# Attention-mask construction moved from the scalar engine to the vector engine, with a new PSUM bank timetable and shorter edge-count matmul groups

A Trainium2 kernel in raw Bass, reviewed for correctness before it was run.

## The reference

~~~python
import numpy as np
import jax
import jax.numpy as jnp
def _softmax(x, axis=-1):
    return jax.nn.softmax(x, axis=axis)
def _gelu(x):
    return jax.nn.gelu(x, approximate=True)
def _silu(x):
    return jax.nn.silu(x)
def _sigmoid(x):
    return jax.nn.sigmoid(x)
def _layernorm(x, axis=-1, eps=1e-05):
    m = jnp.mean(x, axis=axis, keepdims=True)
    v = jnp.var(x, axis=axis, keepdims=True)
    return (x - m) / jnp.sqrt(v + eps)
def _scatter_add(tgt, idx, src, axis=0):
    return tgt.at[idx].add(src)
def _segment_sum(src, seg, n):
    return jax.ops.segment_sum(src, seg, n)
kernel_name = 'mk_adj_preln_d2_adj_r2_ecfc8c'
def setup_inputs(seed: int=0):
    np.random.seed(seed)
    _w = jnp.asarray
    def _rec_inputs():
        import jax
        import jax.numpy as jnp
        _gk = jax.random.key(seed)
        x = -0.0005146 + 1 * jax.random.normal(jax.random.fold_in(_gk, 1), (8, 1024, 128), jnp.float32)
        _a = jax.random.bernoulli(jax.random.fold_in(_gk, 2), 0.0078125, (8, 1024, 1024))
        adj = _a.astype(jnp.int32)
        return (x, adj)
    x, adj = _rec_inputs()
    def _L0_gnn_setup():
        import jax, jax.numpy as jnp
        import numpy as np
        B, N, C, OUT, S = (4, 1024, 128, 128, 25)
        DENSITY = 0.008
        key = jax.random.key(seed)
        kA, kX, kW = jax.random.split(key, 3)
        A = jax.random.bernoulli(kA, DENSITY, (B, N, N)).astype(jnp.int32)
        X = jax.random.normal(kX, (B, N, C), dtype=jnp.float32)
        W = jax.random.normal(kW, (2 * C, OUT), dtype=jnp.float32) * np.float32(1.0 / np.sqrt(2 * C))
        b = jnp.zeros((OUT,), dtype=jnp.float32)
        return {'A': A, 'X': X, 'W': W, 'b': b}
    _L0_gnn_all = _L0_gnn_setup()
    _L0_gnn_in = {k: v for k, v in _L0_gnn_all.items() if k in ('W', 'b')}
    del _L0_gnn_all
    def _L1_gnn_setup():
        import jax, jax.numpy as jnp
        import numpy as np
        DIM = 128
        HEADS = 8
        HEAD_DIM = DIM // HEADS
        DFF = 4 * DIM
        EPS = 1e-05
        def _layernorm(x, g, b):
            m = jnp.mean(x, axis=-1, keepdims=True)
            v = jnp.mean(jnp.square(x - m), axis=-1, keepdims=True)
            return (x - m) * jax.lax.rsqrt(v + EPS) * g + b
        key = jax.random.key(seed)
        ks = jax.random.split(key, 12)
        B, N = (8, 512)
        s = 1.0 / np.sqrt(DIM)
        x = jax.random.normal(ks[0], (B, N, DIM), dtype=jnp.float32)
        adj = jax.random.randint(ks[1], (B, N, N), 0, 2, dtype=jnp.int32)
        return {'x': x, 'adj': adj, 'Wqkv': jax.random.normal(ks[2], (3 * DIM, DIM), jnp.float32) * s, 'bqkv': jnp.zeros((3 * DIM,), jnp.float32), 'Wo': jax.random.normal(ks[3], (DIM, DIM), jnp.float32) * s, 'bo': jnp.zeros((DIM,), jnp.float32), 'ln1_g': jnp.ones((DIM,), jnp.float32), 'ln1_b': jnp.zeros((DIM,), jnp.float32), 'W1': jax.random.normal(ks[4], (DFF, DIM), jnp.float32) * s, 'b1': jnp.zeros((DFF,), jnp.float32), 'W2': jax.random.normal(ks[5], (DIM, DFF), jnp.float32) * (1.0 / np.sqrt(DFF)), 'b2': jnp.zeros((DIM,), jnp.float32), 'ln2_g': jnp.ones((DIM,), jnp.float32), 'ln2_b': jnp.zeros((DIM,), jnp.float32)}
    _L1_gnn_all = _L1_gnn_setup()
    _L1_gnn_in = {k: v for k, v in _L1_gnn_all.items() if k in ('Wqkv', 'bqkv', 'Wo', 'bo', 'ln1_g', 'ln1_b', 'W1', 'b1', 'W2', 'b2', 'ln2_g', 'ln2_b')}
    del _L1_gnn_all
    return {'x': x, 'adj': adj, 'L0_gnn_W': _L0_gnn_in['W'], 'L0_gnn_b': _L0_gnn_in['b'], 'L1_gnn_Wqkv': _L1_gnn_in['Wqkv'], 'L1_gnn_bqkv': _L1_gnn_in['bqkv'], 'L1_gnn_Wo': _L1_gnn_in['Wo'], 'L1_gnn_bo': _L1_gnn_in['bo'], 'L1_gnn_ln1_g': _L1_gnn_in['ln1_g'], 'L1_gnn_ln1_b': _L1_gnn_in['ln1_b'], 'L1_gnn_W1': _L1_gnn_in['W1'], 'L1_gnn_b1': _L1_gnn_in['b1'], 'L1_gnn_W2': _L1_gnn_in['W2'], 'L1_gnn_b2': _L1_gnn_in['b2'], 'L1_gnn_ln2_g': _L1_gnn_in['ln2_g'], 'L1_gnn_ln2_b': _L1_gnn_in['ln2_b']}
def reference(x, adj, L0_gnn_W, L0_gnn_b, L1_gnn_Wqkv, L1_gnn_bqkv, L1_gnn_Wo, L1_gnn_bo, L1_gnn_ln1_g, L1_gnn_ln1_b, L1_gnn_W1, L1_gnn_b1, L1_gnn_W2, L1_gnn_b2, L1_gnn_ln2_g, L1_gnn_ln2_b):
    import jax
    import jax.numpy as jnp
    def _L0_gnn_ref(A, X, W, b):
        import jax, jax.numpy as jnp
        import numpy as np
        B, N, C, OUT, S = (4, 1024, 128, 128, 25)
        DENSITY = 0.008
        mask = A != 0
        neg_inf = jnp.float32(-jnp.inf)
        pri = -jnp.arange(N, dtype=jnp.float32)
        scores = jnp.where(mask, pri, neg_inf)
        vals, idx = jax.lax.top_k(scores, S)
        valid = vals > neg_inf
        feats = jax.vmap(lambda x, i: x[i])(X, idx)
        feats = jnp.where(valid[..., None], feats, neg_inf)
        agg = feats.max(axis=2)
        degree = mask.sum(axis=-1)
        agg = jnp.where((degree <= S)[..., None], jnp.maximum(agg, 0.0), agg)
        h = jnp.concatenate([X, agg], axis=-1)
        out = jax.nn.relu(jnp.einsum('bnf,fo->bno', h, W) + b)
        return out
    def _L1_gnn_ref(x, adj, Wqkv, bqkv, Wo, bo, ln1_g, ln1_b, W1, b1, W2, b2, ln2_g, ln2_b):
        import jax, jax.numpy as jnp
        import numpy as np
        DIM = 128
        HEADS = 8
        HEAD_DIM = DIM // HEADS
        DFF = 4 * DIM
        EPS = 1e-05
        def _layernorm(x, g, b):
            m = jnp.mean(x, axis=-1, keepdims=True)
            v = jnp.mean(jnp.square(x - m), axis=-1, keepdims=True)
            return (x - m) * jax.lax.rsqrt(v + EPS) * g + b
        B, N, _ = x.shape
        eye = jnp.eye(N, dtype=bool)[None]
        allowed = (adj > 0) | (jnp.swapaxes(adj, 1, 2) > 0) | eye
        qkv = x @ Wqkv.T + bqkv
        q, k, v = jnp.split(qkv, 3, axis=-1)
        def heads(t):
            return t.reshape(B, N, HEADS, HEAD_DIM).transpose(0, 2, 1, 3)
        q, k, v = (heads(q), heads(k), heads(v))
        scale = 1.0 / np.sqrt(HEAD_DIM)
        scores = jnp.einsum('bhqd,bhkd->bhqk', q * scale, k)
        scores = jnp.where(allowed[:, None], scores, -jnp.inf)
        attn = jax.nn.softmax(scores, axis=-1)
        ctx = jnp.einsum('bhqk,bhkd->bhqd', attn, v)
        ctx = ctx.transpose(0, 2, 1, 3).reshape(B, N, DIM)
        attn_out = ctx @ Wo.T + bo
        x = _layernorm(x + attn_out, ln1_g, ln1_b)
        ff = jax.nn.relu(x @ W1.T + b1) @ W2.T + b2
        x = _layernorm(x + ff, ln2_g, ln2_b)
        return x
    h = jnp.maximum(_layernorm(x, axis=-1), 0.0)
    x = x + _L0_gnn_ref(adj, h, L0_gnn_W, L0_gnn_b)
    h = jnp.maximum(_layernorm(x, axis=-1), 0.0)
    x = x + _L1_gnn_ref(h, adj, L1_gnn_Wqkv, L1_gnn_bqkv, L1_gnn_Wo, L1_gnn_bo, L1_gnn_ln1_g, L1_gnn_ln1_b, L1_gnn_W1, L1_gnn_b1, L1_gnn_W2, L1_gnn_b2, L1_gnn_ln2_g, L1_gnn_ln2_b)
    return x
_drawn_inputs = setup_inputs
def setup_inputs(seed=0):
    import zlib
    import numpy as np
    out = dict(_drawn_inputs(seed))
    spreads = {'L0_gnn_b': (0.0, 0.1),
     'L1_gnn_bqkv': (0.0, 0.1),
     'L1_gnn_bo': (0.0, 0.1),
     'L1_gnn_ln1_g': (1.0, 0.2),
     'L1_gnn_ln1_b': (0.0, 0.1),
     'L1_gnn_b1': (0.0, 0.298),
     'L1_gnn_b2': (0.0, 0.1),
     'L1_gnn_ln2_g': (1.0, 0.2),
     'L1_gnn_ln2_b': (0.0, 0.1)}
    factors = {}
    for name, (base, spread) in spreads.items():
        noise = np.random.default_rng([zlib.crc32(name.encode()), seed]).standard_normal(out[name].shape)
        drawn = base * np.exp(spread * noise) if base else spread * noise
        out[name] = jnp.asarray(drawn.astype(out[name].dtype))
    for name, factor in factors.items():
        out[name] = (out[name] * factor).astype(out[name].dtype)
    return out
~~~

## The kernel before

This version passed the check below.

Parts that the change does not touch are left out, as marked.

~~~python
import concourse.bass as bass
from concourse import mybir
from contextlib import ExitStack
fp32 = mybir.dt.float32
bf16 = mybir.dt.bfloat16
fp16 = mybir.dt.float16
i32 = mybir.dt.int32
ALU = mybir.AluOpType
ACT = mybir.ActivationFunctionType
AX = mybir.AxisListType
B, N, C = 8, 1024, 128
P = 128
T = N // P
HALF = N // 2
TH = T // 2
S = 25
LW = 32
DEST, COUNT = 25, 26
HEADS, D = 8, 16
DFF = 4 * C
FC = DFF // P
EPS = 1e-5
SCALE = 1.0 / D ** 0.5
MASKED = -float(2 ** 100)
GROUP = 4
SPAN = P // GROUP
VW = D + 1
UNITS = 4
STEPS = UNITS * T
SAFE = 60.0 / SCALE
CHUNKS = 8
CW = N // CHUNKS
MAGIC = float(0x5F3759DF)
NA = 13
BASE = [16, 11, 10, 9, 8, 7, 6, 5]
CUTS = [[18, 20, S], [12, S], [11, S], [10, S], [9, S], [8, S], [7, S], [6, S]]
L0B, BO, B12, BV = range(4)
G2, B2R = range(2)
PROJECTIONS = [(0, 0, 0), (1, 0, 0), (1, 0, 1), (0, 1, 0), (1, 1, 0), (1, 1, 1), (0, 0, 1), (0, 1, 1)]
FAR_AT = {0: [(0, 0), (1, 1)], 1: [(2, 0)], 2: [(3, 1), (4, 0)], 4: [(5, 1)], 5: [(6, 2)], 6: [(7, 2)]}
NEAR_AT = {17: [(0, 2), (1, 0)], 20: [(2, 2)], 21: [(3, 2)], 23: [(4, 2)], 24: [(5, 2), (6, 0)], 25: [(7, 2)]}
HID_AT = {9: [(0, 0), (1, 1)], 10: [(2, 0), (3, 1)], 13: [(4, 1), (5, 2)], 14: [(6, 1), (7, 2)]}
FFN_AT = {11: (0, 0), 12: (0, 1), 15: (1, 0), 16: (1, 1)}
PROJ_AT = {26: [(0, 0), (1, 1)], 27: [(2, 0), (3, 1)], 28: [(4, 2), (5, 0)], 29: [(6, 1), (7, 2)]}
MASK_AT = {7: 0, 9: 1, 11: 2, 13: 3, 15: 4, 17: 5, 19: 6, 21: 7}
AGGS = 4
class Chain:
    def __init__(self, eng, sem):
        self.eng, self.sem, self.n = eng, sem, 0
    def step(self, ins):
        ins.then_inc(self.sem, 1)
        self.n += 1
    def settle(self):
        self.eng.wait_ge(self.sem, self.n)
    def link(self, ins):
        self.step(ins)
        self.settle()
def program(nc, x, adj, L0_W, L0_b, Wqkv, bqkv, Wo, bo, ln1_g, ln1_b, W1, b1, W2, b2, ln2_g, ln2_b, out):
    h_rows = nc.dram_tensor("h_rows", [B * (N + 1), C], fp32).ap()
    lists = [nc.dram_tensor("neighbour_lists%d" % k, [N, LW], i32).ap() for k in range(2)]
    pooled = [nc.dram_tensor("pooled_rows%d" % k, [N, C], fp32).ap() for k in range(2)]
    ctx = ExitStack()
    with ctx:
        def sb(name, shape, dt=fp32):
            return ctx.enter_context(nc.sbuf_tensor(name, shape, dt))
        def sem(name):
            return ctx.enter_context(nc.semaphore(name))
        identf = sb("identf", [P, P])
        identb = sb("identb", [P, P], bf16)
        negident = sb("negident", [P, P], bf16)
        before = sb("before", [P, P], bf16)
# ... lines 72 to 126 left out
        y2 = h2T[:, :].rearrange("p (t c) -> p t c", t=T)
        q_near = sb("q_near", [P, 2, HALF])
        q_far = sb("q_far", [P, 2, 2, HALF])
        k_g0 = sb("k_g0", [P, N])
        k_g1 = sb("k_g1", [P, 2, N])
# ... lines 132 to 152 left out
        sc = ctx.enter_context(nc.psum_tensor("sc", [P, 4, HALF], fp32))
        cb = ctx.enter_context(nc.psum_tensor("cb", [P, HALF], fp32))
        m = ctx.enter_context(nc.psum_tensor("m", [P, 3, HALF], fp32))
# ... lines 156 to 235 left out
        ADJ = [s_adj_in0, s_adj_in1]
        VA = [s_va_in0, s_va_in1]
        VA_LOADS = 16 * (2 * GROUP - 1)
        W_LOADS = 16 * (1 + 3 + 1 + FC + 1 + 2 + 5 + 2 * 2 * GROUP + FC + 2)
# ... lines 240 to 265 left out
        with nc.Block() as block:
            @block.sync
            def _(sp):
# ... lines 269 to 308 left out
                def turn_values(f, hg):
                    sp.wait_ge(s_v_sb, 2 * f + 2)
                    if f:
                        sp.wait_ge(s_pv, STEPS * f - (0 if hg else T))
                    for a in range(GROUP):
                        at = a * SPAN
# ... lines 315 to 466 left out
            def _(dve):
                ch = Chain(dve, s_chain)
                def moments(src, st, mv, tiles=(0, T)):
                    for t in range(*tiles):
                        ch.step(nc.vector.bn_stats(st[:, t, :], src(t)))
# ... lines 472 to 474 left out
                    ch.settle()
                def inverse_roots(mv, w, tiles=(0, T)):
                    k = slice(*tiles)
                    mv, w = mv[:, k, :], w[:, :, k]
# ... lines 479 to 512 left out
                def list_tile(l, t):
                    dve.wait_ge(ADJ[t % 2], 16 * (TH * l + t // 2 + 1))
                    nc.vector.scalar_tensor_tensor(out=keys[:, t, :], in0=adj_t[:, t % 2, :], scalar=0.0, in1=prio[:, :],
                                                   op0=ALU.not_equal, op1=ALU.mult).then_inc(s_adj_used, 1)
                    dve.wait_ge(s_adj_used, l * T + t + 1)
                    for c in range(CHUNKS):
                        ch.step(nc.vector.max(cand[:, t, 8 * c:8 * c + 8], keys[:, t, c * CW:(c + 1) * CW]))
                def merge_pair(t0):
                    pair = (t0, t0 + 1)
                    done = dict.fromkeys(pair, ch.n)
                    for k in range(4):
                        for t in pair:
                            dve.wait_ge(s_chain, done[t])
                            src = left[:, t % 2, :] if k else cand[:, t, :]
                            ch.step(nc.vector.max(vals[:, t, 8 * k:8 * k + 8], src))
                            done[t] = ch.n
                        if k < 3:
                            for t in pair:
                                dve.wait_ge(s_chain, done[t])
                                src = left[:, t % 2, :] if k else cand[:, t, :]
                                ch.step(nc.vector.match_replace(out=left[:, t % 2, :], in_to_replace=vals[:, t, 8 * k:8 * k + 8], in_values=src, imm_value=0.0))
# ... lines 534 to 556 left out
                def make_lists(r):
                    ch.link(nc.vector.tensor_scalar(rprod[:, :, 0:S], vals[:, :, 0:S], 0.0, None, ALU.is_gt))
                    ch.link(nc.vector.tensor_reduce(cnt[:, :], rprod[:, :, 0:S], AX.X, ALU.add))
                    levels = level[:, :].rearrange("p (a v) -> p a v", a=1).to_broadcast([P, T, COUNT])
                    counts = cnt[:, :].rearrange("p (t a) -> p t a", a=1).to_broadcast([P, T, COUNT])
                    ch.step(nc.vector.tensor_tensor(above[:, :, :], counts, levels, ALU.is_gt))
                    ch.link(nc.vector.tensor_tensor(onehot[:, :, :], counts, levels, ALU.is_equal))
                    ch.link(nc.vector.tensor_reduce(rprod[:, 0, :], above[:, :, :].rearrange("p t v -> p v t"), AX.X, ALU.add))
                    nc.vector.tensor_copy(abovesum[:, :], rprod[:, 0, :]).then_inc(s_rank_in, 1)
                    if r:
                        dve.wait_ge(s_lists_out, 16 * T * r)
                    ch.step(nc.vector.tensor_scalar(lst[:, :, 0:S], vals[:, :, 0:S], -1.0, float(N + r * (N + 1)), ALU.mult, ALU.add))
                    ch.step(nc.vector.tensor_copy(lst[:, :, DEST:DEST + 1], node_i[:, :].rearrange("p (t a) -> p t a", a=1)))
                    nc.vector.tensor_copy(lst[:, :, COUNT:COUNT + 1], cnt[:, :].rearrange("p (t a) -> p t a", a=1)).then_inc(s_ranks, 1)
                def list_ranks(r):
                    dve.wait_ge(s_rank_counts, r + 1)
                    dve.wait_ge(s_ranks, 2 * r + 1)
                    ch.settle()
                    ch.link(nc.vector.tensor_tensor(rprod[:, :, :], m[:, 2, 0:T * COUNT].rearrange("p (t v) -> p t v", t=T), onehot[:, :, :], ALU.mult))
                    ch.link(nc.vector.tensor_reduce(cnt[:, :], rprod[:, :, :], AX.X, ALU.add))
                    nc.vector.tensor_copy(rank_i[:, :], cnt[:, :]).then_inc(s_ranks, 1)
                def pool_tile(f, t):
# ... lines 579 to 589 left out
                    def further(level):
                        lo, hi = BASE[t], CUTS[t][level]
                        at = ch.n
                        if level + 1 < len(CUTS[t]):
# ... lines 594 to 602 left out
                            ch.n = at + many
                        else:
                            dve.wait_ge(s_more[f][t], 16 * (hi - lo))
                            for v in slots_of(t, i, lo, hi):
# ... lines 607 to 614 left out
                    with dve.Else():
                        dve.sem_inc(s_chain, ch.n - at)
                    ch.settle()
                    dve.sem_inc(s_pooled, 1)
                def context(g, u):
                    qh, hg = divmod(u, 2)
                    dve.wait_ge(s_ctx_rows, UNITS * g + u + 1)
                    c = m[:, 2, :].rearrange("p (t g d) -> p t g d", t=TH, g=GROUP)
                    ch.link(nc.vector.reciprocal(rden[:, :, :], c[:, :, :, D]))
                    rd = rden[:, :, :].rearrange("p t (g a) -> p t g a", a=1).to_broadcast([P, TH, GROUP, D])
                    o = ctxn[:, qh * TH:(qh + 1) * TH, hg * GROUP * D:(hg + 1) * GROUP * D].rearrange("p t (g d) -> p t g d", d=D)
                    nc.vector.tensor_tensor(o, c[:, :, :, 0:D], rd, ALU.mult).then_inc(s_ctxn, 1)
                def residual(p):
                    for h in range(2):
                        dve.wait_ge(s_proj_ready, 2 * p + h + 1)
                        k = slice(h * TH, (h + 1) * TH)
                        nc.vector.scalar_tensor_tensor(out=y[:, k, :], in0=h2[:, p % 2, k, :], scalar=0.0,
                                                       in1=m[:, h, :].rearrange("p (t c) -> p t c", t=TH), op0=ALU.max, op1=ALU.add).then_inc(s_y_ready, 1)
                    dve.wait_ge(s_y_ready, 2 * p + 2)
                    moments(lambda t: y[:, t, :], st3, mv3)
                    ch.link(inverse_roots(mv3, nw3))
                    for t in range(T):
                        nc.vector.tensor_scalar(y[:, t, :], y[:, t, :], nw3[:, 4, t:t + 1], nw3[:, 3, t:t + 1], ALU.mult, ALU.add).then_inc(s_n_ready, 1)
                def finish(p, h):
                    tiles = (h * TH, (h + 1) * TH)
                    k = slice(*tiles)
                    def ffn(t):
                        return m[:, h, t % TH * C:(t % TH + 1) * C]
                    dve.wait_ge(s_ffn_ready, 2 * p + h + 1)
                    moments(ffn, st4, mv4, tiles)
                    ch.link(inverse_roots(mv4, nw4, tiles))
                    dve.wait_ge(s_qk_ready, 8 * min(p + 2, B))
                    if p:
                        dve.wait_ge(s_out_stored, 32 * p)
                    for t in range(*tiles):
                        nc.vector.tensor_scalar(y2[:, t, :], ffn(t), nw4[:, 4, t:t + 1], nw4[:, 3, t:t + 1], ALU.mult, ALU.add).then_inc(s_ffn_used, 1)
                    dve.wait_ge(s_ffn_used, T * p + (h + 1) * TH)
                    ch.link(nc.vector.tensor_tensor(y2[:, k, :], y2[:, k, :], rows[:, G2:G2 + 1, :].to_broadcast([P, TH, C]), ALU.mult))
                    dve.wait_ge(s_x1b, p + 1)
                    nc.vector.tensor_tensor(y2[:, k, :], y2[:, k, :], x1[:, p % 2, k, :], ALU.add).then_inc(s_out_ready, 1)
                def linear(f):
# ... lines 656 to 664 left out
                    for h in range(2):
                        for t in range(h * TH, (h + 1) * TH):
                            last = nc.vector.tensor_scalar(h2[:, f % 2, t, :], x1[:, f % 2, t, :], nw2[:, 4, t:t + 1], nw2[:, 3, t:t + 1], ALU.mult, ALU.add)
                        last.then_inc(s_h2_ready, 1)
                def largest(f):
                    def amax_of(j, a, g, v):
                        ch.step(nc.vector.tensor_reduce(amax[:, a, g, j:j + 1], v, AX.X, ALU.max, apply_absolute_value=True))
                    dve.wait_ge(s_qk_sb, 8 * f + 3)
                    amax_of(0, 0, 0, q_near[:, 0, :])
                    amax_of(0, 1, 0, k_g0[:, 0:HALF])
                    amax_of(1, 1, 0, k_g0[:, HALF:N])
                    dve.wait_ge(s_qk_sb, 8 * f + 6)
                    amax_of(0, 0, 1, q_near[:, 1, :])
                    amax_of(0, 1, 1, k_g1[:, f % 2, 0:HALF])
                    amax_of(1, 1, 1, k_g1[:, f % 2, HALF:N])
                def largest_rest(f):
                    def amax_of(j, a, g, v):
                        ch.step(nc.vector.tensor_reduce(amax[:, a, g, j:j + 1], v, AX.X, ALU.max, apply_absolute_value=True))
                    dve.wait_ge(s_qk_sb, 8 * f + 8)
                    amax_of(1, 0, 0, q_far[:, f % 2, 0, :])
                    amax_of(1, 0, 1, q_far[:, f % 2, 1, :])
                    ch.settle()
                    ch.link(nc.vector.tensor_reduce(pmax[:, :, :], amax[:, :, :, :], AX.X, ALU.max))
                    nc.vector.tensor_tensor(prod[:, :], pmax[:, 0, :], pmax[:, 1, :], ALU.mult).then_inc(s_prod_ready, 1)
                    dve.wait_ge(s_flag_row, f + 1)
                    ch.link(nc.vector.tensor_reduce(nflag[0:1, :], m[0:1, 2, 0:HEADS], AX.X, ALU.max))
                    nc.vector.tensor_scalar(nflag_i[0:1, f % 2:f % 2 + 1], nflag[0:1, :], SAFE, None, ALU.is_gt).then_inc(s_nflag, 1)
                def wide_maxima(g, qh):
# ... lines 693 to 696 left out
                    with dve.If(wide > 0):
# ... lines 698 to 701 left out
                        dve.wait_ge(s_gmax, at + count)
                        nc.vector.tensor_scalar(shift[:, :], shift[:, :], -1.0, None, ALU.mult).then_inc(s_gshift, 1)
                        dve.wait_ge(s_gshift_row, 2 * g + qh + 1)
                        nc.vector.tensor_copy(shf[:, :], sc[0:count, 0, 0:P]).then_inc(s_gshift, 1)
                    with dve.Else():
                        dve.sem_inc(s_gmax, count)
                        dve.sem_inc(s_gshift, 2)
                setup()
                for s in range(-3, B + 1):
                    g, p, f, r, l = s, s - 1, s + 1, s + 2, s + 3
                    if live(g):
                        wide_maxima(g, 0)
                    if live(f):
                        pool_tile(f, 3)
                    if live(p):
                        context(p, 3)
                    if live(r):
                        find_crowded()
                        crowded_tiles(r)
                        make_lists(r)
                    if live(f):
                        pool_tile(f, 4)
                    if live(p):
                        residual(p)
                    if live(f):
                        pool_tile(f, 5)
                    if live(r):
                        list_ranks(r)
                    if s == -2:
                        bias_tiles()
                    if live(l):
                        list_tile(l, 0)
                    if live(f):
                        pool_tile(f, 6)
                    if live(g):
                        context(g, 0)
                    if live(l):
                        dve.wait_ge(s_x_in, 16 * (l + 1))
                        moments(lambda t: xh[:, t, :], st1, mv1)
                        inverse_roots(mv1, nw1).then_inc(s_rstd1, 1)
                        list_tile(l, 1)
                        merge_pair(0)
                    late = live(f) and not live(g)
                    if live(l) and not late:
                        list_tile(l, 2)
                        list_tile(l, 3)
                        merge_pair(2)
                    if live(f):
                        pool_tile(f, 7)
                    if live(p):
                        finish(p, 0)
                    if live(g):
                        wide_maxima(g, 1)
                    if live(p):
                        finish(p, 1)
                    if live(g):
                        context(g, 1)
                    if live(f):
                        linear(f)
                    if live(r):
                        pool_tile(r, 0)
                    if live(l) and not late:
                        list_tile(l, 4)
                    if live(r):
                        pool_tile(r, 1)
                    if live(g):
                        context(g, 2)
                    if live(l) and not late:
                        list_tile(l, 5)
                        merge_pair(4)
                    if live(f):
                        largest(f)
                    if live(l) and not late:
                        list_tile(l, 6)
                    if live(r):
                        pool_tile(r, 2)
                    if live(f):
                        largest_rest(f)
                    if live(l) and late:
                        for t in range(2, T - 2, 2):
                            list_tile(l, t)
                            list_tile(l, t + 1)
                            merge_pair(t)
                        list_tile(l, 6)
                    if live(l):
                        list_tile(l, 7)
                        merge_pair(6)
            @block.scalar
            def _(act):
                def setup():
                    act.wait_ge(s_setup, 3)
                    for a in range(2):
                        act.wait_ge(s_wT_ready, 1)
                        nc.scalar.activation(wqk[:, a, :, :].rearrange("p g (h w) -> p (g h) w", h=GROUP)[:, :, 0:D],
                                             sc[:, 0, a * C:(a + 1) * C].rearrange("p (h d) -> p h d", d=D), ACT.Copy)
                    nc.scalar.activation(wv[:, :], sc[:, 0, 2 * C:3 * C], ACT.Copy)
                    nc.scalar.activation(woT[:, :], sc[:, 0, 3 * C:4 * C], ACT.Copy).then_inc(s_wT_sb, 1)
                    act.wait_ge(s_wT_ready, 2)
                    nc.scalar.activation(stage_w1, sc[:, 1, :], ACT.Copy)
                    nc.scalar.activation(w1T[:, :], sc[:, 1, :], ACT.Copy, scale=g1c[:, 0:1]).then_inc(s_wT_sb, 1)
                    act.wait_ge(s_wT_ready, 3)
                    nc.scalar.activation(w2T[:, :, :], sc[:, 2, :].rearrange("p (c o) -> p c o", c=FC), ACT.Copy).then_inc(s_wT_sb, 1)
                def half_out(dst, bank, ready, n, done, func=ACT.Copy):
                    act.wait_ge(ready, n)
                    nc.scalar.activation(dst, m[:, bank, :], func).then_inc(done, 1)
                def halves_out(dst, g, ready, done, func=ACT.Copy):
                    for h in range(2):
                        half_out(dst[:, h * HALF:(h + 1) * HALF], h, ready, 2 * g + h + 1, done, func)
                def bar(g, kt, bank, half, counts, done):
                    act.wait_ge(counts, T * g + kt + 1)
                    nc.scalar.activation(barred[:, kt, half * HALF:(half + 1) * HALF], m[:, bank, :], ACT.Relu, bias=1.0, scale=-1.0).then_inc(done, 1)
                def exps(g, n):
                    i = STEPS * g + n
                    for pair in range(2):
                        act.wait_ge(s_scores, 2 * i + pair + 1)
                        if i >= 2 and pair == 0:
                            act.wait_ge(s_pv, i - 1)
                        nc.scalar.activation(probs[:, i % 2, 2 * pair:2 * pair + 2, :], sc[:, 2 * pair:2 * pair + 2, :], ACT.Exp, scale=SCALE).then_inc(s_probs, 1)
                def context_out(g, u):
                    act.wait_ge(s_pv, STEPS * g + T * (u + 1))
                    if UNITS * g + u:
                        act.wait_ge(s_ctx_rows, UNITS * g + u)
                    nc.scalar.activation(ctx_raw[:, :], cb[:, :], ACT.Copy).then_inc(s_ctx_sb, 1)
                def load_mask_tile(i):
                    f, t = divmod(i, T)
                    act.dma_start(adj_m[:, :], adj[f, t * P:(t + 1) * P, :]).then_inc(s_mask_in, 16)
                def mask_tile(f, t):
                    i = T * f + t
                    act.wait_ge(s_mask_in, 16 * (i + 1))
                    nc.scalar.activation(m1[:, t, :], adj_m[:, :], ACT.Relu).then_inc(s_m1_ready, 1)
                    if i + 1 < B * T:
                        act.wait_ge(s_m1_ready, i + 1)
                        load_mask_tile(i + 1)
                def first_norm(l, t):
                    if t == 0:
                        act.wait_ge(s_rstd1, l + 1)
                    nc.scalar.activation(xh[:, t, :], xh[:, t, :], ACT.Relu, bias=nw1[:, 3, t:t + 1], scale=nw1[:, 4, t:t + 1]).then_inc(s_h_ready, 1)
                def hidden(p, c, bank):
                    half, k = divmod(c, FC)
                    act.wait_ge(s_hid_ready, 2 * FC * p + c + 1)
                    if half and k == 0:
                        act.wait_ge(s_ffn_ready, 2 * p + 1)
                    nc.scalar.activation(hid[:, k, :], m[:, bank, :], ACT.Relu, bias=b1c[:, k:k + 1]).then_inc(s_hid_sb, 1)
                def projection(f, j, bank):
                    a, hg, _h = PROJECTIONS[j]
                    act.wait_ge(s_qk_ready, 8 * f + j + 1)
                    nc.scalar.activation(projected(j, f), m[:, bank, :], ACT.Identity, bias=bqk[:, a, hg:hg + 1]).then_inc(s_qk_sb, 1)
                def value_rows(f, h):
                    act.wait_ge(s_v_ready, 2 * f + h + 1)
                    if f and h == 0:
                        act.wait_ge(s_va_in0, VA_LOADS * f)
                        act.wait_ge(s_va_in1, VA_LOADS * f)
                    nc.scalar.activation(v_rows[:, :, h * TH:(h + 1) * TH, 0:D].rearrange("p g t d -> p t g d"),
                                         m[:, h, :].rearrange("p (t g d) -> p t g d", t=TH, d=D), ACT.Copy).then_inc(s_v_sb, 1)
                setup()
                act.wait_ge(s_setup_dve, 2)
                load_mask_tile(0)
                for s in range(-3, B + 1):
                    g, p, f, r, l = s, s - 1, s + 1, s + 2, s + 3
                    for n in range(STEPS):
                        if live(g):
                            exps(g, n)
                        if n == 0 and live(p):
                            context_out(p, 3)
                        if n in (8, 16, 24) and live(g):
                            context_out(g, n // T - 1)
                        if live(g):
                            for kt, bank in FAR_AT.get(n, ()):
                                bar(g, kt, bank, 1, s_far_counts, s_far_ready)
                        if n == 3 and live(p):
                            halves_out(turned, p, s_ctxT_ready, s_ctxT_sb)
                        if n == 8 and live(p):
                            halves_out(turned, p, s_nT_ready, s_nT_sb)
                        if live(p):
                            for c, bank in HID_AT.get(n, ()):
                                hidden(p, c, bank)
                        if live(f) and n in MASK_AT:
                            mask_tile(f, MASK_AT[n])
                        if live(l) and n in (22, 23):
                            for t in range((n - 22) * TH, (n - 21) * TH):
                                first_norm(l, t)
                        if live(f):
                            if n in (18, 19):
                                h = n - 18
                                half_out(hT[:, h * HALF:(h + 1) * HALF], 0, s_hT_ready, 2 * f + h + 1, s_hT_sb)
                            for kt, bank in NEAR_AT.get(n, ()):
                                bar(f, kt, bank, 0, s_near_counts, s_near_ready)
                            if n == 20:
                                halves_out(aT, f, s_aT_ready, s_aT_sb)
                            if n == 25:
                                if p >= 0:
                                    act.wait_ge(s_out_stored, 32 * (p + 1))
                                halves_out(h2T, f, s_h2T_ready, s_h2T_sb, ACT.Relu)
                            if n == 30:
                                value_rows(f, 0)
                                value_rows(f, 1)
                            for j, bank in PROJ_AT.get(n, ()):
                                projection(f, j, bank)
            @block.tensor
            def _(pe):
                freed = [None, None, None]
# ... lines 903 to 905 left out
                def bias_rows(bank, j):
                    nc.tensor.matmul(m[:, bank, :], onesb[:, :], bias_t[:, j:j + 1, :].to_broadcast([P, TH, C]), start=True, stop=False)
                def transposes(bank, src, done):
                    refill(bank)
                    for t in range(TH):
                        last = nc.tensor.transpose(m[:, bank, t * C:(t + 1) * C], src[:, t, :], identf[:, :])
                    last.then_inc(done, 1)
                def setup():
                    pe.wait_ge(s_w_in, W_LOADS)
                    pe.wait_ge(s_setup, 3)
                    for g in range(3):
                        for j in range(4):
                            k = 4 * g + j
                            last = nc.tensor.transpose(sc[:, g, j * C:(j + 1) * C], wstage[:, k * C:(k + 1) * C], identf[:, :])
                        last.then_inc(s_wT_ready, 1)
                    pe.wait_ge(s_wT_sb, 3)
                    for c in range(FC):
                        last = nc.tensor.matmul(m[:, 0, c:c + 1], stage_w1[:, c * P:(c + 1) * P], g1c[:, 1:2], start=True, stop=True)
                    last.then_inc(s_b1_ready, 1)
                    freed[0] = (s_bias_ready, 1)
                def count_edges(f, kt, bank, half, counts):
                    pe.wait_ge(s_m1_ready, T * f + (T if half else max(kt + 1, TH)))
                    refill(bank)
                    o = m[:, bank, :]
                    nc.tensor.matmul(o, identb[:, :], m1[:, kt, half * HALF:(half + 1) * HALF], start=True, stop=False)
                    if kt // TH == half:
                        a = kt % TH * P
                        nc.tensor.matmul(o[:, a:a + P], identb[:, :], identb[:, :], start=False, stop=False)
                    for j in range(TH):
                        last = nc.tensor.matmul(o[:, j * P:(j + 1) * P], m1[:, half * TH + j, kt * P:(kt + 1) * P], identb[:, :],
                                                start=False, stop=(j == TH - 1))
                    last.then_inc(counts, 1)
                def rank_counts(r):
                    pe.wait_ge(s_rank_in, r + 1)
                    refill(2)
                    for t in range(T):
                        o = m[:, 2, t * COUNT:(t + 1) * COUNT]
                        nc.tensor.matmul(o, onesb[:, :], abovesum[:, :], start=True, stop=False)
                        for e in range(t):
                            nc.tensor.matmul(o, onesb[:, :], onehot[:, e, :], start=False, stop=False)
                        last = nc.tensor.matmul(o, before[:, :], onehot[:, t, :], start=False, stop=True)
                    last.then_inc(s_rank_counts, 1)
                    freed[2] = (s_ranks, 2 * (r + 1))
                def wide_scores(g, qh, hint):
                    i0 = STEPS * g + 2 * T * qh
                    if i0:
                        pe.wait_ge(s_probs, 2 * i0)
# ... lines 953 to 962 left out
                def wide_pass(g, qh):
                    count = HEADS * TH
                    at = (2 * g + qh) * count
                    pe.wait_ge(s_far_ready if qh else s_near_ready, T * (g + 1))
                    for i in range(count):
                        h, tq = divmod(i, TH)
# ... lines 969 to 972 left out
                        for kt in range(T):
                            o = sc[:, 2 * (i % 2) + kt // TH, kt % TH * P:(kt % TH + 1) * P]
                            nc.tensor.matmul(o, q[a:a + SPAN, tq * P:(tq + 1) * P], keys_of(h // GROUP, g, kt)[a:a + SPAN, :], start=True, stop=False)
                            cols = slice(qh * HALF + tq * P, qh * HALF + (tq + 1) * P)
                            for c in range(GROUP):
                                b = (c + h) % GROUP
                                last = nc.tensor.matmul(o[:, c * SPAN:(c + 1) * SPAN], barred[:, kt, cols], negident[:, b * SPAN:(b + 1) * SPAN],
                                                        start=False, stop=(c == GROUP - 1))
                        last.then_inc(s_gscores, 1)
                    pe.wait_ge(s_gshift, 4 * g + 2 * qh + 1)
                    nc.tensor.transpose(sc[0:count, 0, 0:P], shift[:, :], identf[:, :]).then_inc(s_gshift_row, 1)
                    pe.wait_ge(s_shift_in, 16 * HEADS * (2 * g + qh + 1))
                    pe.br("ready_%d_%d" % (g, qh))
                def scores(g, n):
                    i = STEPS * g + n
                    u, kt = divmod(n, T)
                    qh, hg = divmod(u, 2)
# ... lines 990 to 993 left out
                    if u == 0:
                        pe.wait_ge(s_near_ready, T * g + kt + 1)
                    if u == 2:
                        pe.wait_ge(s_far_ready, T * g + kt + 1)
                    k, q = keys_of(hg, g, kt), queries_of(hg, g, qh)
                    for a in range(GROUP):
                        part = slice(a * SPAN, (a + 1) * SPAN)
                        nc.tensor.matmul(sc[:, a, :], k[part, :], q[part, :], start=True, stop=False)
                    for a in range(GROUP):
                        for c in range(GROUP):
                            b = slice((c + a) % GROUP * SPAN, ((c + a) % GROUP + 1) * SPAN)
                            last = nc.tensor.matmul(sc[c * SPAN:(c + 1) * SPAN, a, :], negident[b, b], barred[b, kt, qh * HALF:(qh + 1) * HALF],
                                                    start=False, stop=True)
                        if a % 2:
                            last.then_inc(s_scores, 1)
                def contexts(i):
                    g, n = divmod(i, STEPS)
                    u, kt = divmod(n, T)
                    pe.wait_ge(s_probs, 2 * i + 2)
# ... lines 1013 to 1038 left out
                def hidden(p, c, bank):
                    half, k = divmod(c, FC)
                    pe.wait_ge(s_nT_sb, 2 * p + half + 1)
                    refill(bank)
                    nc.tensor.matmul(m[:, bank, :], w1T[:, k * P:(k + 1) * P], turned[:, half * HALF:(half + 1) * HALF], start=True, stop=True).then_inc(s_hid_ready, 1)
                    freed[bank] = (s_hid_sb, 2 * FC * p + c + 1)
                def forward(p, half, part):
                    if part == 0:
                        refill(half)
                        bias_rows(half, B12)
                    pe.wait_ge(s_hid_sb, 2 * FC * p + (half + 1) * FC)
                    for t in range(2 * part, 2 * part + 2):
                        o = m[:, half, t * C:(t + 1) * C]
# ... lines 1052 to 1080 left out
                def projection(f, j, bank):
# ... lines 1082 to 1084 left out
                    if a == 0:
                        nc.tensor.matmul(m[:, bank, :], wqk[:, a, hg, :], half, start=True, stop=True).then_inc(s_qk_ready, 1)
                    else:
                        tiles = half.rearrange("p (t n) -> p t n", t=TH)
# ... lines 1089 to 1098 left out
                for s in range(-3, B + 1):
                    g, p, f, r, l = s, s - 1, s + 1, s + 2, s + 3
                    for n in range(STEPS):
# ... lines 1102 to 1135 left out
                        if live(r):
                            if n == 3:
                                pe.wait_ge(s_full_ready, r + 1)
                                refill(2)
                                nc.tensor.transpose(m[0:1, 2, 0:P], full[:, 0:1], identf[:, :]).then_inc(s_full_rows, 1)
                                freed[2] = (s_rank_in, r + 1)
                            if n == 7:
# ... lines 1143 to 1175 left out
_INS = ['x', 'adj', 'L0_gnn_W', 'L0_gnn_b', 'L1_gnn_Wqkv', 'L1_gnn_bqkv', 'L1_gnn_Wo', 'L1_gnn_bo', 'L1_gnn_ln1_g', 'L1_gnn_ln1_b',
        'L1_gnn_W1', 'L1_gnn_b1', 'L1_gnn_W2', 'L1_gnn_b2', 'L1_gnn_ln2_g', 'L1_gnn_ln2_b']
_OUTS = [((B, N, C), 'float32')]
def kernel(**inputs):
# ... lines 1180 to 1185 left out
    for name in _INS:
        a = _np.ascontiguousarray(inputs[name])
        arrays[f"in_{name}_dram"] = a
        args.append(nc.dram_tensor(f"in_{name}_dram", a.shape, _mybir.dt.from_np(a.dtype), kind="ExternalInput").ap())
    for i, (shape, dtype) in enumerate(_OUTS):
        dt = _mybir.dt.from_np(_np.dtype(dtype))
        args.append(nc.dram_tensor(f"out_{i}_dram", shape, dt, kind="ExternalOutput").ap())
# ... lines 1193 to 1196 left out
~~~

## The change

The "not connected" mask `barred` was built by a ScalarE Relu over a PSUM count that held the adjacency tile, its transpose and the identity. The change lets TensorE count only the transpose and the identity. One VectorE `scalar_tensor_tensor` then tests `-count >= m1`, which folds in the forward edges directly from SBUF. This removes a 512-column matmul per mask tile and takes sixteen activations per graph off ScalarE. The tables `FAR_AT` and `NEAR_AT` are respaced, mostly onto bank 2, so that PE's bank order follows VectorE's program order.

~~~diff
--- before.py
+++ after.py
@@ -36,13 +36,15 @@
 CUTS = [[18, 20, S], [12, S], [11, S], [10, S], [9, S], [8, S], [7, S], [6, S]]
 L0B, BO, B12, BV = range(4)
 G2, B2R = range(2)
 PROJECTIONS = [(0, 0, 0), (1, 0, 0), (1, 0, 1), (0, 1, 0), (1, 1, 0), (1, 1, 1), (0, 0, 1), (0, 1, 1)]
-FAR_AT = {0: [(0, 0), (1, 1)], 1: [(2, 0)], 2: [(3, 1), (4, 0)], 4: [(5, 1)], 5: [(6, 2)], 6: [(7, 2)]}
-NEAR_AT = {17: [(0, 2), (1, 0)], 20: [(2, 2)], 21: [(3, 2)], 23: [(4, 2)], 24: [(5, 2), (6, 0)], 25: [(7, 2)]}
+FAR_AT = {0: [(0, 0), (1, 1)], 2: [(2, 0), (3, 1)], 4: [(4, 2)], 6: [(5, 2)], 9: [(6, 2)], 11: [(7, 2)]}
+NEAR_AT = {17: [(0, 2)], 19: [(1, 2)], 20: [(2, 2)], 21: [(3, 2)], 23: [(4, 2)], 24: [(5, 2)], 27: [(6, 2)], 30: [(7, 2)]}
 HID_AT = {9: [(0, 0), (1, 1)], 10: [(2, 0), (3, 1)], 13: [(4, 1), (5, 2)], 14: [(6, 1), (7, 2)]}
 FFN_AT = {11: (0, 0), 12: (0, 1), 15: (1, 0), 16: (1, 1)}
 PROJ_AT = {26: [(0, 0), (1, 1)], 27: [(2, 0), (3, 1)], 28: [(4, 2), (5, 0)], 29: [(6, 1), (7, 2)]}
+FAR_BANK = {kt: bank for pairs in FAR_AT.values() for kt, bank in pairs}
+NEAR_BANK = {kt: bank for pairs in NEAR_AT.values() for kt, bank in pairs}
 MASK_AT = {7: 0, 9: 1, 11: 2, 13: 3, 15: 4, 17: 5, 19: 6, 21: 7}
 AGGS = 4
 class Chain:
     def __init__(self, eng, sem):
@@ -623,8 +625,24 @@
                     ch.link(nc.vector.reciprocal(rden[:, :, :], c[:, :, :, D]))
                     rd = rden[:, :, :].rearrange("p t (g a) -> p t g a", a=1).to_broadcast([P, TH, GROUP, D])
                     o = ctxn[:, qh * TH:(qh + 1) * TH, hg * GROUP * D:(hg + 1) * GROUP * D].rearrange("p t (g d) -> p t g d", d=D)
                     nc.vector.tensor_tensor(o, c[:, :, :, 0:D], rd, ALU.mult).then_inc(s_ctxn, 1)
+                def bar_far(g, *tiles):
+                    if g:
+                        dve.wait_ge(s_scores, 2 * STEPS * g)
+                    for kt in tiles:
+                        dve.wait_ge(s_far_counts, T * g + kt + 1)
+                        bar(kt, 1, FAR_BANK[kt]).then_inc(s_far_ready, 1)
+                def bar_near(f, *tiles):
+                    if f:
+                        dve.wait_ge(s_scores, 2 * (STEPS * (f - 1) + 2 * T))
+                    for kt in tiles:
+                        dve.wait_ge(s_near_counts, T * f + kt + 1)
+                        bar(kt, 0, NEAR_BANK[kt]).then_inc(s_near_ready, 1)
+                def bar(kt, half, bank):
+                    cols = slice(half * HALF, (half + 1) * HALF)
+                    return nc.vector.scalar_tensor_tensor(out=barred[:, kt, cols], in0=m[:, bank, :], scalar=-1.0, in1=m1[:, kt, cols],
+                                                          op0=ALU.mult, op1=ALU.is_ge)
                 def residual(p):
                     for h in range(2):
                         dve.wait_ge(s_proj_ready, 2 * p + h + 1)
                         k = slice(h * TH, (h + 1) * TH)
@@ -710,32 +728,42 @@
                 for s in range(-3, B + 1):
                     g, p, f, r, l = s, s - 1, s + 1, s + 2, s + 3
                     if live(g):
                         wide_maxima(g, 0)
+                        bar_far(g, 0, 1)
                     if live(f):
                         pool_tile(f, 3)
+                    if live(g):
+                        bar_far(g, 2, 3)
                     if live(p):
                         context(p, 3)
                     if live(r):
                         find_crowded()
                         crowded_tiles(r)
                         make_lists(r)
                     if live(f):
                         pool_tile(f, 4)
+                    if live(g):
+                        bar_far(g, 4)
                     if live(p):
                         residual(p)
+                    if live(g):
+                        bar_far(g, 5)
                     if live(f):
                         pool_tile(f, 5)
                     if live(r):
                         list_ranks(r)
                     if s == -2:
                         bias_tiles()
                     if live(l):
                         list_tile(l, 0)
+                    if live(g):
+                        bar_far(g, 6)
                     if live(f):
                         pool_tile(f, 6)
                     if live(g):
                         context(g, 0)
+                        bar_far(g, 7)
                     if live(l):
                         dve.wait_ge(s_x_in, 16 * (l + 1))
                         moments(lambda t: xh[:, t, :], st1, mv1)
                         inverse_roots(mv1, nw1).then_inc(s_rstd1, 1)
@@ -753,20 +781,28 @@
                     if live(g):
                         wide_maxima(g, 1)
                     if live(p):
                         finish(p, 1)
+                    if live(f):
+                        bar_near(f, 0)
                     if live(g):
                         context(g, 1)
                     if live(f):
+                        bar_near(f, 1, 2, 3)
                         linear(f)
+                        bar_near(f, 4)
                     if live(r):
                         pool_tile(r, 0)
                     if live(l) and not late:
                         list_tile(l, 4)
+                    if live(f):
+                        bar_near(f, 5)
                     if live(r):
                         pool_tile(r, 1)
                     if live(g):
                         context(g, 2)
+                    if live(f):
+                        bar_near(f, 6)
                     if live(l) and not late:
                         list_tile(l, 5)
                         merge_pair(4)
                     if live(f):
@@ -775,8 +811,9 @@
                         list_tile(l, 6)
                     if live(r):
                         pool_tile(r, 2)
                     if live(f):
+                        bar_near(f, 7)
                         largest_rest(f)
                     if live(l) and late:
                         for t in range(2, T - 2, 2):
                             list_tile(l, t)
@@ -806,11 +843,8 @@
                     nc.scalar.activation(dst, m[:, bank, :], func).then_inc(done, 1)
                 def halves_out(dst, g, ready, done, func=ACT.Copy):
                     for h in range(2):
                         half_out(dst[:, h * HALF:(h + 1) * HALF], h, ready, 2 * g + h + 1, done, func)
-                def bar(g, kt, bank, half, counts, done):
-                    act.wait_ge(counts, T * g + kt + 1)
-                    nc.scalar.activation(barred[:, kt, half * HALF:(half + 1) * HALF], m[:, bank, :], ACT.Relu, bias=1.0, scale=-1.0).then_inc(done, 1)
                 def exps(g, n):
                     i = STEPS * g + n
                     for pair in range(2):
                         act.wait_ge(s_scores, 2 * i + pair + 1)
@@ -827,8 +861,10 @@
                     act.dma_start(adj_m[:, :], adj[f, t * P:(t + 1) * P, :]).then_inc(s_mask_in, 16)
                 def mask_tile(f, t):
                     i = T * f + t
                     act.wait_ge(s_mask_in, 16 * (i + 1))
+                    if f:
+                        act.wait_ge(s_far_ready, T * (f - 1) + (t + 1 if t < TH else T))
                     nc.scalar.activation(m1[:, t, :], adj_m[:, :], ACT.Relu).then_inc(s_m1_ready, 1)
                     if i + 1 < B * T:
                         act.wait_ge(s_m1_ready, i + 1)
                         load_mask_tile(i + 1)
@@ -864,11 +900,8 @@
                         if n == 0 and live(p):
                             context_out(p, 3)
                         if n in (8, 16, 24) and live(g):
                             context_out(g, n // T - 1)
-                        if live(g):
-                            for kt, bank in FAR_AT.get(n, ()):
-                                bar(g, kt, bank, 1, s_far_counts, s_far_ready)
                         if n == 3 and live(p):
                             halves_out(turned, p, s_ctxT_ready, s_ctxT_sb)
                         if n == 8 and live(p):
                             halves_out(turned, p, s_nT_ready, s_nT_sb)
@@ -883,10 +916,8 @@
                         if live(f):
                             if n in (18, 19):
                                 h = n - 18
                                 half_out(hT[:, h * HALF:(h + 1) * HALF], 0, s_hT_ready, 2 * f + h + 1, s_hT_sb)
-                            for kt, bank in NEAR_AT.get(n, ()):
-                                bar(f, kt, bank, 0, s_near_counts, s_near_ready)
                             if n == 20:
                                 halves_out(aT, f, s_aT_ready, s_aT_sb)
                             if n == 25:
                                 if p >= 0:
@@ -926,15 +957,14 @@
                 def count_edges(f, kt, bank, half, counts):
                     pe.wait_ge(s_m1_ready, T * f + (T if half else max(kt + 1, TH)))
                     refill(bank)
                     o = m[:, bank, :]
-                    nc.tensor.matmul(o, identb[:, :], m1[:, kt, half * HALF:(half + 1) * HALF], start=True, stop=False)
-                    if kt // TH == half:
-                        a = kt % TH * P
-                        nc.tensor.matmul(o[:, a:a + P], identb[:, :], identb[:, :], start=False, stop=False)
                     for j in range(TH):
+                        loops = half * TH + j == kt
                         last = nc.tensor.matmul(o[:, j * P:(j + 1) * P], m1[:, half * TH + j, kt * P:(kt + 1) * P], identb[:, :],
-                                                start=False, stop=(j == TH - 1))
+                                                start=True, stop=not loops)
+                        if loops:
+                            last = nc.tensor.matmul(o[:, j * P:(j + 1) * P], identb[:, :], identb[:, :], start=False, stop=True)
                     last.then_inc(counts, 1)
                 def rank_counts(r):
                     pe.wait_ge(s_rank_in, r + 1)
                     refill(2)
~~~

## The check

The check is the build for the chip, then a run in the instruction-level simulator with its race detector on. The run must end, and the outputs must be finite and agree with the reference within bounds. The ways it can end:

A. it passes
B. a data race: two accesses to the same memory (SBUF, PSUM or DRAM) that nothing orders, a PSUM bank conflict among them
C. a semaphore race: a wait that different increments can meet, or an increment or clear that is not ordered with a wait and can change what the wait sees
D. deadlock or hang: instructions wait on each other for ever, whether the build finds the cycle, the simulator stops, or the run times out
E. NaN or inf turns up in an output or on the way
F. wrong values: finite, but they differ from the reference by more than the check allows
G. a read of memory that was never written or still holds another tile's data, or an access out of bounds
H. the build refuses the kernel: no space, an operand or instruction that the hardware rules do not allow, or a check of the builder such as low-precision accumulation
I. the chip stops the program with an error

## The review, before the run

**Deadlock over bank 2 (least trusted).** PE's `refill(bank)` now waits on VectorE, and VectorE runs in program order, so the two orders must agree.
- PE's early order on bank 2 is: `full` (n=3), far 4 (n=4), far 5 (n=6), `rank_counts` (n=7), far 6 (n=9), far 7 (n=11).
- VectorE's order is `make_lists`, `bar_far(g, 4)`, `residual`, `bar_far(g, 5)`, `list_ranks`, `bar_far(g, 6)`, `context(g, 0)`, `bar_far(g, 7)`. The orders agree if the context rows of unit 0 fall between far 6 and far 7.
- The PE line that issues those rows is not shown. ScalarE's `context_out` runs at n=8, 16, 24 and 0, so n=10, 18, 26 and 2 fit. The new tables leave 10, 18 and 26 free.
- Near tiles: 0 (n=17), context 1, tiles 1 to 3 (n=19, 20, 21), `linear`, 4 (n=23), 5 (n=24), context 2, 6 (n=27), two projections, 7 (n=30), then presumably the flag row. VectorE lists them in the same order.
- `bar_far(g, 5)` sits behind `residual(p)`, and `rank_counts` at n=7 waits for it. The output projection must therefore come before n=7 on PE. ScalarE's `halves_out(turned, ...)` at n=3 makes that likely.
- Banks 0 and 1 at n=2: `bar_far(g, 2, 3)` precedes `context(p, 3)`, and the turned transposes come after. No cycle.

**ScalarE's new wait.** `mask_tile` at n=15 needs all eight far bars. Those need PE only to n=11 and ScalarE only to about n=10. No cycle.

**`m1` overwrite.**
- Far counts read `m1` tiles 4 to 7 on PE; the forward matmul over tile kt is gone. Tiles 0 to 3 are then read only by `bar_far` of the same tile, so waiting for `T * (f - 1) + t + 1` is exact.
- Tiles 4 to 7 wait for `T`, which covers every far count.
- The previous graph's near reads precede its far bars on VectorE, and PE's near counts precede those through `s_near_counts`.

**`m1` read by VectorE.** PE waits for `T * f + (T if half else max(kt + 1, TH))` before it counts, and VectorE waits for the count. Tile kt is therefore written.

**`barred` overwrite.**
- `bar_far` waits for `2 * STEPS * g`: all 64 increments of each earlier graph, so the last far reads (n=16..31) are done.
- `bar_near` waits for `2 * (STEPS * (f - 1) + 2 * T)`: steps 0..15, the only near readers.
- `wide_pass` reads precede the matching scores on PE.
- For graph 0 nothing earlier exists, and both waits are skipped.

**`barred` read.** `scores` and `wide_pass` still wait on `s_near_ready` and `s_far_ready`. Each has eight increments per graph from one engine, in tile order 0..7.

**Semaphore races.** `s_scores`, `s_near_counts` and `s_far_counts` come only from PE. The two ready semaphores now come only from VectorE. All only grow.

**PSUM groups.** Four groups with `start=True` share a bank. Per the Trainium skill's PSUM page, a start clears written bits over the bank but keeps data. The identity is added straight after its own block, before the next start, so it accumulates. `rank_counts` already uses this form.

**Numerics.** With count and `m1` non-negative, `-count >= m1` holds only when both are 0; -0.0 >= 0.0 is true. Output is exactly 1 or 0, as before. Block `half * TH + j == kt` is the old diagonal block.

**Operands.** One PSUM input and one SBUF input, each 128 × 512, with immediate -1.0. The Trainium skill's PSUM page allows one PSUM tensor input on VectorE. `FAR_BANK` and `NEAR_BANK` derive from the tables PE is expected to walk.

**Edges.** `bar_near` runs under `live(f)` and `bar_far` under `live(g)`, including step -1 and the last graph.

Chances: A 0.80, B 0.05, C 0.02, D 0.08, E 0.005, F 0.02, G 0.01, H 0.01, I 0.005.

Forecast: A

## The result

The version passed the check. It also gave the right result on a Trainium2 chip.

## An earlier try

An earlier version of this change deadlocked:

~~~text
DeadlockException: Deadlock detected!
simulate(): machine quiescent with 29 timeline(s) still parked — deadlock:
  core 0 I-152: parked on SemWait { wait: SyncWait { sync_type: semaphore, id: 111, ant_name: Some("adj_used"), wait_mode: sem_ge_imm, wait_value: Some(19), wait_reg: None }, receive_overhead_ns: 0 }
  core 0 I-17417: parked on SemWait { wait: SyncWait { sync_type: semaphore, id: 233, ant_name: Some("scores"), wait_mode: sem_ge_imm, wait_value: Some(1), wait_reg: None }, receive_overhead_ns: 8 }
  core 0 I-17419: parked on DeviceAcquire { device: Engine { engine: Activation, component: WAIT_STAGE }, role: OTHER, parts: DeviceParts { mask: 65535, mode: 0 } }
  core 0 I-17421: parked on DeviceAcquire { device: Engine { engine: Activation, component: WAIT_STAGE }, role: OTHER, parts: DeviceParts { mask: 65535, mode: 0 } }
  core 0 I-17423: parked on DeviceAcquire { device: Engine { engine: Activation, component: WAIT_STAGE }, role: OTHER, parts: DeviceParts { mask: 65535, mode: 0 } }
  core 0 I-17425: parked on DeviceAcquire { device: Engine { engine: Activation, component: WAIT_STAGE }, role: OTHER, parts: DeviceParts { mask: 65535, mode: 0 } }
[cut]
~~~

From that version to this one:

~~~diff
--- before.py
+++ after.py
@@ -806,20 +806,20 @@
                         list_tile(l, 5)
                         merge_pair(4)
                     if live(f):
                         largest(f)
                     if live(l) and not late:
                         list_tile(l, 6)
                     if live(r):
                         pool_tile(r, 2)
                     if live(f):
+                        bar_near(f, 7)
                         largest_rest(f)
-                        bar_near(f, 7)
                     if live(l) and late:
                         for t in range(2, T - 2, 2):
                             list_tile(l, t)
                             list_tile(l, t + 1)
                             merge_pair(t)
                         list_tile(l, 6)
                     if live(l):
                         list_tile(l, 7)
                         merge_pair(6)
@@ -856,20 +856,20 @@
                     if UNITS * g + u:
                         act.wait_ge(s_ctx_rows, UNITS * g + u)
                     nc.scalar.activation(ctx_raw[:, :], cb[:, :], ACT.Copy).then_inc(s_ctx_sb, 1)
                 def load_mask_tile(i):
                     f, t = divmod(i, T)
                     act.dma_start(adj_m[:, :], adj[f, t * P:(t + 1) * P, :]).then_inc(s_mask_in, 16)
                 def mask_tile(f, t):
                     i = T * f + t
                     act.wait_ge(s_mask_in, 16 * (i + 1))
-                    if f and t == 0:
-                        act.wait_ge(s_far_ready, T * f)
+                    if f:
+                        act.wait_ge(s_far_ready, T * (f - 1) + (t + 1 if t < TH else T))
                     nc.scalar.activation(m1[:, t, :], adj_m[:, :], ACT.Relu).then_inc(s_m1_ready, 1)
                     if i + 1 < B * T:
                         act.wait_ge(s_m1_ready, i + 1)
                         load_mask_tile(i + 1)
                 def first_norm(l, t):
                     if t == 0:
                         act.wait_ge(s_rstd1, l + 1)
                     nc.scalar.activation(xh[:, t, :], xh[:, t, :], ACT.Relu, bias=nw1[:, 3, t:t + 1], scale=nw1[:, 4, t:t + 1]).then_inc(s_h_ready, 1)
                 def hidden(p, c, bank):
~~~

## Which parts matter

Each of these was run through the same check:

- the change without its part at lines 779 to 831 (from `largest_rest(f)`) of the kernel before: deadlocked ("DeadlockException: Deadlock detected! / simulate(): machine quiescent with 29 timeline(s) still parked — deadlock: /   core 0 I-152: parked on SemWait { wait: SyncWait { sync_type: semaphore, id: 111, ant_name: Some("adj_used"), wait_mode: sem_ge_imm, wait_value: Some(19), wait_reg: None }, receive_overhead_ns: 0 }")

## Why

**Near tile 7 and the flag row.** In the passing version the VectorE program has `bar_near(f, 7)` and then `largest_rest(f)`. Inside the latter stands `dve.wait_ge(s_flag_row, f + 1)`, followed by a read of `m[0:1, 2, 0:HEADS]`. PE counts near tile 7 into bank 2 at n=30, by `30: [(7, 2)]`, and the flag row uses the same bank. VectorE thus empties bank 2 before it waits for PE's next use of it.

The earlier try had these two calls the other way round and deadlocked. On VectorE, the `s_flag_row` wait came first and the bar of near tile 7 behind it. On PE, the count of tile 7 came first and the flag row behind it, with a bank refill in between. VectorE waited for the flag row, and PE waited for the bar that stood behind that wait. The PE lines for the flag row and for `freed` after a count are left out, so PE's half is inferred; VectorE's own parked wait is not among the printed lines either.

The printed tool text fits.
- `adj_used` is waited for at 19, which is 8·2 + 2 + 1, the list tile l=2, t=2. With l = s + 3 that is step s=-1. There `late` is true, so this tile stands behind `largest_rest(f)` and `bar_near(f, 7)` on VectorE.
- `scores` is waited for at 1, which is ScalarE's first `exps(0, 0)` at s=0. ScalarE had therefore passed all of s=-1, including eight `projection` calls and both `value_rows`. Hence `s_qk_sb` had been given its eight increments for graph 0, and of the semaphore waits inside `largest_rest(0)` the flag row is the one left.

**The run with a part left out.** Leaving out the part at lines 779 to 831 deadlocked with the same first parked wait. That span covers the `bar_near(f, 7)` call, ScalarE's old `bar` helper and the `mask_tile` wait. With the call absent rather than late, `s_near_ready` stops at 7 for graph 0 and the same refill would starve.

**The mask wait.** The earlier try waited at t=0 (n=7) for all `T * f` far bars, while PE counts far tiles 6 and 7 only at n=9 and n=11. Each step's scores use all four slots of `sc`, so PE needs ScalarE's later `exps` to get there. That looks like a second cycle. It cannot be the printed one: for f=0 the wait is skipped, and f=1 reaches it at n=7 of s=0, after the stop. The passing version asks for tiles 0 to t at t=0..3 (n=7, 9, 11, 13; counted at n=0 and 2), and for all eight at t=4 (n=15, counted by n=11). The mask change alone was not run.

**Overwrites.** `m1` tiles 0 to 3 have `bar_far` of the same tile as their last reader. Tiles 4 to 7 also feed every far count, which `T` covers. `barred` is guarded by `2 * STEPS * g` for the far half and by steps 0..15 for the near half.

**Accumulation.** Each block now has `start=True`, and the identity follows its own block at once. On a chip, moved after the loop, it would, for any block but the last, meet bits cleared by a later start and overwrite the transposed edges (not run).

**Values.** `-count >= m1` is 1 only when both non-negative values are 0.

Not settled: the exact PE instruction that was parked, since the list is cut, and whether the `wide` branch was taken.

## On a chip

The result states that this version also gave the right values on a Trainium2 chip, so for that run the values are settled. One place where silence would be dangerous is the accumulation order: the Trainium skill's PSUM page says that cleared written bits raise no error and only a comparison shows them. Other inputs, and the data-dependent `wide` branch, rest on nothing shown.

## The review in hindsight

The forecast was right. The deciding step was the bank 2 order written out for both engines, ending in "7 (n=30), then presumably the flag row. VectorE lists them in the same order." The earlier try differs in that order, and in the mask wait, and deadlocked.

The second useful step was to check the `mask_tile` wait against the count timetable: n=15 needs far bars that PE counts by n=11. The earlier form of that wait, at n=7, would have failed this test on paper.

One real weakness is emphasis. The review spent its detail on the far half and settled near tile 7 with "presumably". It did not say that `largest_rest` holds its own wait on `s_flag_row`, which is what makes the placement of `bar_near(f, 7)` a matter of deadlock rather than of speed. That wait is visible in the code. The PE flag-row line is left out, so the word itself was fair.

## What to carry to other kernels

When the emptying of a PSUM bank moves to another engine, write that engine's program order beside PE's order of uses of the bank, including waits inside helper calls: here a bar one call too late, behind a wait for PE's next use, went with a deadlock. For a new wait that protects a buffer, check the step at which it stands against the step at which the last awaited item can be produced, and ask per tile for what all of that tile's readers, on every engine, need and no more. Read parked semaphore values back into trip numbers; they show how far an engine had got and can rule out a suspect that had not been reached.
